# A change to a kernel

A Trainium2 kernel in raw Bass. Each change is traced through the code before it is run; then its result is given, and at the end why.

## The inputs

The reference program's inputs, by name, type and shape:

~~~text
L0_attn_x: float32 [16, 256, 256]
L0_attn_w_q_down: float32 [192, 256]
L0_attn_q_norm_w: float32 [192]
L0_attn_w_q_nope: float32 [2048, 192]
L0_attn_w_q_rope: float32 [1024, 192]
L0_attn_w_kv_down: float32 [64, 256]
L0_attn_kv_norm_w: float32 [64]
L0_attn_w_k_nope: float32 [2048, 64]
L0_attn_w_v_up: float32 [2048, 64]
L0_attn_w_k_rope: float32 [64, 256]
L0_attn_w_o: float32 [256, 2048]
L0_ffn_up_kernel: float32 [256, 1024]
L0_ffn_up_bias: float32 [1024]
L0_ffn_down_kernel: float32 [1024, 256]
L0_ffn_down_bias: float32 [256]
~~~

## The kernel

This version passes the check below. Parts that the changes do not touch are left out, as marked.

~~~python
import math
from contextlib import ExitStack
import concourse.bass as bass
from concourse import mybir
F32, F16, BF16, I32 = mybir.dt.float32, mybir.dt.float16, mybir.dt.bfloat16, mybir.dt.int32
ALU, ACT, AX = mybir.AluOpType, mybir.ActivationFunctionType, mybir.AxisListType
P = 128
B, S, HID = 16, 256, 256
NH, NOPE, ROPE, VD = 16, 128, 64, 128
QC, KVC, FF = 192, 64, 1024
HD = KVC + ROPE
QT = S // P
CT = HID // P
QB = QC - P
QUAD = 4
NQ = NH // QUAD
PAIRS = NH // 2
FT = FF // P
BLOCK = 32
DOWN = QC + KVC + ROPE
SCALE = (NOPE + ROPE) ** -0.5
LN_EPS, RMS_EPS = 1e-5, 1e-6
UP = 64.0
WMAX = 2.0 ** 7
PLIFT = 2.0 ** 14
# ... lines 26 to 48 stand in the diff
    ([("blocks", 0), ("wo", 0)], [("abs", 0), ("wo", 1)]),
    ([("n", 0)], [("wo", 2)]),
    ([("wo", 3), ("levels", 0)], [("n", 1)]),
    ([("wo", 4), ("levels", 1)], [("wo", 5)]),
    ([("n", 2), ("levels", 2)], [("wo", 6)]),
    ([("wo", 7), ("values", 0)], [("n", 3)]),
# ... lines 55 to 57 left out
    ([("blocks", 1)], [("abs", 1), ("nscale", 0)]),
    ([("levels", 3)], []),
    ([("levels", 4)], []),
    ([("levels", 5)], [("values", 1)]),
# ... lines 62 to 74 stand in the diff
    def __init__(self, const, pair=None):
        self.const, self.pair, self.parity = const, pair, const % 2
    def plus(self, d):
        return Batch(self.const + d, self.pair)
    def at(self, per, extra):
        v = per * self.const + extra
# ... lines 81 to 86 stand in the diff
    eng.wait_ge(sem, value)
def build(nc, x, w_q_down, q_norm_w, w_q_nope, w_q_rope, w_kv_down, kv_norm_w, w_k_nope, w_v_up,
          w_k_rope, w_o, up_kernel, up_bias, down_kernel, down_bias, rope_table, out):
    ctx = ExitStack()
    with ctx:
# ... lines 92 to 103 left out
        n_hi = sb("n_hi", [P, PAIRS, HID], F16)
        n_lo = sb("n_lo", [P, PAIRS, HID], F16)
        up_q = sb("up_q", [P, CT, FF], BF16)
        dn_q = sb("dn_q", [P, FT, HID], BF16)
        ub = sb("ub", [P, FT])
        db = sb("db", [P, HID])
# ... lines 110 to 112 left out
        xf = sb("xf", [P, QT, HID])
        xb = sb("xb", [P, QT, HID])
# ... lines 115 to 119 left out
        xn = sb("xn", [P, QT, HID])
        xT = sb("xT", [P, CT, S])
# ... lines 122 to 136 left out
        qtok = [sb(f"qtok{i}", [P, QUAD, HD]) for i in range(4)]
        qr = [sb(f"qr{i}", [P, 2, QUAD, ROPE]) for i in range(2)]
# ... lines 139 to 145 left out
        x1 = sb("x1", [P, QT, HID])
        x1b = sb("x1b", [P, QT, HID])
        x2n = sb("x2n", [P, QT, HID])
# ... lines 149 to 155 left out
        ob = sb("ob", [P, QT, HID])
        late = sb("late", [P, 10240])
        q_hi0, q_lo0 = sb("q_hi0", [P, NH, S], F16), sb("q_lo0", [P, NH, S], F16)
        def carve(at, n, dt=F32):
            a = late[:, at:at + n]
            return a if dt is F32 else a.bitcast(dt)
# ... lines 162 to 164 left out
        ot_hi = carve(6144, 1024, F16).rearrange("p (j s) -> p j s", j=PAIRS)
        ot_lo = carve(7168, 1024, F16).rearrange("p (j s) -> p j s", j=PAIRS)
        g_hi = carve(8192, 1024, F16).rearrange("p (f s) -> p f s", f=FT)
        g_lo = carve(9216, 1024, F16).rearrange("p (f s) -> p f s", f=FT)
# ... lines 169 to 193 left out
        bank = [ctx.enter_context(nc.psum_tensor(f"bank{i}", [P, 512], F32)) for i in range(8)]
        l_bank, t_bank, o_bank, f_bank, b_bank = bank[0:2], bank[2:4], bank[4], bank[5:7], bank[7]
# ... lines 196 to 216 left out
        back_filled, back_act, back_dve = sem("back_filled"), sem("back_act"), sem("back_dve")
# ... lines 218 to 238 left out
        def prep_bank(i):
            return prep_banks[i % 6] if i < early else b_bank
# ... lines 241 to 246 left out
        def prep_free(pe, i):
            if before(i) is not None:
                pe.wait_ge(prep_act if prep[before(i)][2] == "act" else prep_dve, prep_count(before(i)))
        def front_bank(n, j):
            return f_bank[(NF * n.parity + FRONT.index(j)) % 2]
        def free_front(pe, n, j):
            k = FRONT.index(j) - 2
            m = n if k >= 0 else n.plus(-1)
            if m.pair is None and m.const < 0:
                return
            old = FRONT[k]
            if old[0] in ACT_LAST:
                pe.wait_ge(front_act, m.at(NF, FRONT.index(old) + 1))
            else:
                pe.wait_ge(front_dve, m.at(NFD, FRONT_DVE.index(old) + 1))
        def free_back(pe, n, j):
            k = BACK.index(j) - 1
            m = n if k >= 0 else n.plus(-1)
            if m.pair is None and m.const < 0:
                pe.wait_ge(prep_act, prep_count(len(prep) - 1))
                return
            old = BACK[k]
            if old[0] in ACT_LAST:
                pe.wait_ge(back_act, m.at(NBA, BACK_ACT.index(old) + 1))
            else:
                pe.wait_ge(back_dve, m.at(NBD, BACK_DVE.index(old) + 1))
# ... lines 273 to 279 left out
        def tok(t):
            return slice(t * P, (t + 1) * P)
# ... lines 282 to 284 left out
        def _(sp):
# ... lines 286 to 288 left out
            def dram(a, n):
                if n.pair is None:
                    return a[n.const]
                return a[bass.ds(n.pair * 2 + n.const, 1)].rearrange("o p t c -> p (o t) c")
            def load_back(n):
                wait(sp, x1_ready, n.at(1, 0))
                sp.dma_start(xb[:], dram(xr, n)).then_inc(xb_loaded, 16)
            def store(n):
                sp.wait_ge(ob_ready, n.at(1, 1))
                sp.dma_start(dram(outr, n), ob[:]).then_inc(stored, 16)
# ... lines 299 to 315 left out
            load_front(Batch(1))
            sp.wait_ge(prep_filled, prep_at["upT", 3] + 1)
            sp.dma_start(w_nat.rearrange("p (m d) -> p m d", m=FT),
                         down_kernel.rearrange("(m p) d -> p m d", p=P)).then_inc(dn_loaded, 16)
# ... lines 320 to 339 stand in the diff
            pool.memset(ident[:], 0.0).then_inc(ident_zeroed, 1)
            pool.wait_ge(ident_zeroed, 1)
            pool.affine_select(out=ident[:], in_=ident[:], compare_op=ALU.not_equal, fill=1.0, base=0,
                               pattern=[[-1, P]], channel_multiplier=1).then_inc(ident_made, 1)
# ... lines 344 to 349 left out
            def prep_task(j):
                kind, k = j
                if kind == "bound":
                    maximum(2)
                elif kind == "nscale":
                    maximum(3)
                elif kind == "blocks":
                    pool.wait_ge(blocks_ready, k + 1)
                    pool.tensor_tensor(blocks_of(w_x), blocks_of(w_T), spread(blk[:, 2, :]),
                                       ALU.mult).then_inc(x_scaled, 1)
                    pool.wait_ge(sign_ready, k + 1)
                    pool.tensor_tensor(blocks_of(w_16[:]), blocks_of(w_16[:]), spread(blk[:, 3, :]),
                                       ALU.mult).then_inc(step_ready, 1)
# ... lines 363 to 369 left out
            def task(n, j):
                kind, k = j
                if kind == "ln1" or kind == "ln2":
                    if kind == "ln2":
                        pool.wait_ge(x1_ready, n.at(1, 1))
                        if not n.first():
                            pool.wait_ge(ob_ready, n.at(1, 0))
                        pool.tensor_tensor(x1b[:], x1[:], db[:].unsqueeze(1).to_broadcast([P, QT, HID]),
                                           ALU.add).then_inc(x1b_ready, 1)
                    ln(n, int(kind == "ln2"))
                elif kind == "D":
                    pool.wait_ge(front_act, n.at(NF, FRONT.index(j) + 1))
# ... lines 382 to 394 left out
                elif kind == "Q":
                    pool.wait_ge(front_act, n.at(NF, FRONT.index(j) + 1))
                    q, t, hf = qtok[k % 4][:, :, KVC:HD], k % 2, ROPE // 2
                    cos, sin = rope[:, t, 0, :], rope[:, t, 1, :]
                    pool.tensor_tensor(qr[k % 2][:, 0], q, cos.unsqueeze(1).to_broadcast([P, QUAD, ROPE]),
                                       ALU.mult).then_inc(qr_parts, 1)
                    pool.tensor_tensor(qr[k % 2][:, 1, :, 0:hf], q[:, :, hf:ROPE],
                                       sin[:, 0:hf].unsqueeze(1).to_broadcast([P, QUAD, hf]),
                                       ALU.mult).then_inc(qr_parts, 1)
                    pool.tensor_tensor(qr[k % 2][:, 1, :, hf:ROPE], q[:, :, 0:hf],
                                       sin[:, hf:ROPE].unsqueeze(1).to_broadcast([P, QUAD, hf]),
# ... lines 406 to 408 left out
                elif kind == "up":
                    pool.wait_ge(back_act, n.at(NBA, BACK_ACT.index(j) + 1))
# ... lines 411 to 414 left out
                    pool.tensor_tensor(gw[:], gv[:], gelu_k[:].unsqueeze(1).to_broadcast([P, 2, S]),
                                       ALU.add).then_inc(gw_ready, 1)
                    pool.wait_ge(gw_ready, n.at(4, k + 1))
                    pool.tensor_tensor(gz[:], gw[:], u, ALU.mult).then_inc(gz_ready, 1)
# ... lines 419 to 456 stand in the diff
            act.dma_start(qn_b, q_norm_w[P:QC].unsqueeze(1)).then_inc(norms_loaded, 16)
            act.dma_start(kvn_r[:], kv_norm_w.unsqueeze(0).to_broadcast([P, KVC])).then_inc(norms_loaded, 16)
            act.dma_start(kvn_c[0:KVC], kv_norm_w.unsqueeze(1)).then_inc(norms_loaded, 16)
            act.dma_start(kvn_c[KVC:P], kv_norm_w.unsqueeze(1)).then_inc(norms_loaded, 16)
            act.dma_start(rope[:], rope_table.rearrange("(t p) w c -> p t w c", p=P)).then_inc(rope_loaded, 16)
            act.dma_start(ub_n[:], up_bias.rearrange("(f p) -> f p", p=P)).then_inc(vec_loaded, 16)
            act.dma_start(db[:], down_bias.unsqueeze(0).to_broadcast([P, HID])).then_inc(vec_loaded, 16)
            act.wait_ge(ident_made, 1)
            act.activation(ident16[:], ident[:], ACT.Copy).then_inc(ident16_made, 1)
            def read_out(kind, k):
# ... lines 467 to 471 left out
                elif kind == "ub":
                    ins = act.activation(ub[:], src[:, 0:FT], ACT.Copy)
                elif kind == "wo":
                    ins = act.activation(woT[:, k % 2].rearrange("p h c -> p (h c)"), src[:], ACT.Copy)
                elif kind == "n":
                    if k == 0:
                        act.wait_ge(norms_loaded, 16 * 5)
                    ins = act.activation(nf[:, 2 * k:2 * k + 2, :].rearrange("p j c -> p (j c)"), src[:],
                                         ACT.Copy, scale=kvn_c)
# ... lines 481 to 484 left out
                else:
                    ins = act.activation(dn_q[:, 4 * k:4 * k + 4, :].rearrange("p f d -> p (f d)"),
                                         src[:].bitcast(BF16), ACT.Copy)
                ins.then_inc(prep_act, 1)
            def prep_task(j):
                kind, k = j
                if kind in PREP_ROLES:
                    read_out(kind, k)
                elif kind == "abs":
                    act.wait_ge(prep_act, prep_count(prep_at["upT" if k == 0 else "dnT", 3]))
                    if k:
                        act.wait_ge(prep_filled, prep_at["upB", CT - 1] + 1)
                    act.activation(w_16[:], w_T, ACT.Sign).then_inc(sign_ready, 1)
                    act.wait_ge(x_scaled, k + 1)
                    act.activation(w_x, w_x, ACT.Abs).then_inc(x_abs, 1)
            def task(n, j):
                kind, k = j
                if kind in ("xT", "D", "KT", "cT", "Q", "QT"):
                    src = front_bank(n, j)
                    act.wait_ge(front_filled, n.at(NF, FRONT.index(j) + 1))
                    if kind == "xT":
                        act.activation(xT[:], src[:].rearrange("p (m s) -> p m s", m=CT),
                                       ACT.Copy).then_inc(front_act, 1)
                    elif kind == "D":
                        act.activation(sq[:, k, 0:QC], src[:, 0:QC], ACT.Square, scale=QC ** -0.5,
                                       accum_out=ssq[:, k, 0:1])
                        act.activation(sq[:, k, QC:QC + KVC], src[:, QC:QC + KVC], ACT.Square, scale=KVC ** -0.5,
                                       accum_out=ssq[:, k, 1:2])
                        act.activation(raw[:, k, :], src[:, 0:DOWN], ACT.Copy).then_inc(front_act, 1)
                    elif kind == "KT":
                        act.activation(k_hi[n.parity][:], src[:, 0:S], ACT.Copy,
                                       scale=UP).then_inc(front_act, 1)
                    elif kind == "cT":
                        act.activation(ca_hi[:], src[:, 0:S], ACT.Copy, scale=UP)
                        act.activation(cb[0:QB, :], src[0:QB, S:2 * S], ACT.Copy,
                                       scale=UP).then_inc(front_act, 1)
                    elif kind == "Q":
                        act.activation(qtok[k % 4][:].rearrange("p h c -> p (h c)"), src[:],
                                       ACT.Copy).then_inc(front_act, 1)
                    else:
                        g, t = k // 2, k % 2
                        act.activation(q_hi[n.parity][:, QUAD * g:QUAD * g + QUAD, tok(t)],
                                       src[:].rearrange("p (h s) -> p h s", h=QUAD),
                                       ACT.Copy, scale=1.0 / UP).then_inc(front_act, 1)
                elif kind in ("OT", "x2T", "up"):
                    act.wait_ge(back_filled, n.at(NB_, BACK.index(j) + 1))
                    if kind == "OT":
                        t, half = k % 2, k // 2
                        act.activation(ot_hi[:, 4 * half:4 * half + 4, tok(t)],
                                       b_bank[:].rearrange("p (j s) -> p j s", j=4),
                                       ACT.Copy, scale=1.0 / PLIFT).then_inc(back_act, 1)
                    elif kind == "x2T":
                        act.activation(x2_hi[:], b_bank[:].rearrange("p (m s) -> p m s", m=CT), ACT.Copy,
                                       scale=UP).then_inc(back_act, 1)
                    else:
                        if k >= 2:
                            act.wait_ge(g_ready, n.at(4, k - 1))
                        for i in range(2):
                            last = act.activation(gu[k % 2][:, i, :], b_bank[:, S * i:S * (i + 1)],
                                                  ACT.Identity, scale=1.0 / UP,
                                                  bias=ub[:, 2 * k + i:2 * k + i + 1])
                        last.then_inc(back_act, 1)
                elif kind == "gelu":
                    act.wait_ge(gz_ready, n.at(4, k + 1))
                    wait(act, g_ready, n.at(4, k))
                    act.activation(gt[:], gz[:], ACT.Tanh, scale=GELU_C * GELU_A).then_inc(gt_ready, 1)
            def exps(n, h):
                act.wait_ge(bias_ready, n.at(NH, h + 1))
                wait(act, probsT_ready, n.at(NH, h - 1))
                for t in range(QT):
                    last = act.activation(pr[h % 2][:, t, :], l_bank[h % 2][:, S * t:S * (t + 1)], ACT.Exp,
                                          scale=inv_s, bias=ebias[:, h % 2, t:t + 1],
                                          accum_out=rsum[:, h, t:t + 1])
                last.then_inc(probs_ready, 1)
            def pt_high(n, h):
                act.wait_ge(probsT_ready, n.at(NH, h + 1))
                wait(act, pv_done, n.at(NH, h - 1))
                act.activation(pt_hi[h % 2][:].rearrange("p k s -> p (k s)"), t_bank[h % 2][:],
                               ACT.Copy, scale=PLIFT).then_inc(pt_hi_ready, 1)
            def split_high(g):
                cols = slice(512 * g, 512 * (g + 1))
                if g == 0:
                    act.wait_ge(w_scaled, 1)
                act.activation(wa_hi[:, cols], flat(wf_a)[:, cols], ACT.Copy, scale=s_w)
                act.activation(wb_hh[0:QB, cols], flat(wf_b)[0:QB, cols], ACT.Copy, scale=s_w[0:QB])
                act.activation(wb_hh[QB:P, cols], flat(wf_b)[0:QB, cols], ACT.Copy,
# ... lines 571 to 614 stand in the diff
            def step(ins):
                steps[0] += 1
                ins.then_inc(prep_step, 1)
# ... lines 618 to 642 left out
            def products():
# ... lines 644 to 647 left out
                for i, (kind, k, who) in enumerate(prep):
# ... lines 649 to 679 left out
            def prep_task(j):
# ... lines 681 to 720 left out
                elif kind == "nscale":
# ... lines 722 to 728 left out
                    low(flat(n_lo[:]), flat(nf), flat(n_hi[:]), s_n).then_inc(n_split, 1)
# ... lines 730 to 741 left out
            def task(n, j):
# ... lines 743 to 748 left out
                elif kind in ("KT", "cT", "QT"):
                    dve.wait_ge(front_act, n.at(NF, FRONT.index(j) + 1))
# ... lines 751 to 753 left out
                    elif kind == "cT":
                        low(cb[QB:P, :], src[0:QB, S:2 * S], cb[0:QB, :], UP)
                        low(ca_lo[:], src[:, 0:S], ca_hi[:], UP).then_inc(front_dve, 1)
                    else:
                        g, t = k // 2, k % 2
                        low(q_lo[n.parity][:, QUAD * g:QUAD * g + QUAD, tok(t)],
                            src[:].rearrange("p (h s) -> p h s", h=QUAD),
                            q_hi[n.parity][:, QUAD * g:QUAD * g + QUAD, tok(t)],
                            1.0 / UP).then_inc(front_dve, 1)
                elif kind == "scale":
# ... lines 764 to 774 left out
                elif kind == "OT":
                    t, half = k % 2, k // 2
                    dve.wait_ge(back_act, n.at(NBA, BACK_ACT.index(j) + 1))
                    hs = slice(4 * half, 4 * half + 4)
                    low(ot_lo[:, hs, tok(t)], b_bank[:].rearrange("p (j s) -> p j s", j=4),
                        ot_hi[:, hs, tok(t)], 1.0 / PLIFT).then_inc(back_dve, 1)
                elif kind == "proj":
                    dve.wait_ge(back_filled, n.at(NB_, BACK.index(j) + 1))
                    dve.wait_ge(xb_loaded, n.at(16, 16))
                    dve.scalar_tensor_tensor(out=x1[:], in0=b_bank[:].rearrange("p (t c) -> p t c", t=QT),
# ... lines 785 to 789 left out
                elif kind == "ln2":
                    ln_apply(n, 1, x1, x2n, x2n_ready)
                elif kind == "x2T":
                    dve.wait_ge(back_act, n.at(NBA, BACK_ACT.index(j) + 1))
                    low(x2_lo[:], b_bank[:].rearrange("p (m s) -> p m s", m=CT), x2_hi[:],
                        UP).then_inc(back_dve, 1)
                elif kind == "split":
# ... lines 797 to 800 left out
                    dve.tensor_scalar(g_hi[:, 2 * k:2 * k + 2, :], gt[:], s_g, None,
                                      ALU.mult).then_inc(g_hi_ready, 1)
                    dve.wait_ge(g_hi_ready, n.at(4, k + 1))
                    low(g_lo[:, 2 * k:2 * k + 2, :], gt[:], g_hi[:, 2 * k:2 * k + 2, :],
                        s_g).then_inc(g_ready, 1)
                elif kind == "down":
                    dve.wait_ge(back_filled, n.at(NB_, BACK.index(j) + 1))
                    dve.wait_ge(x1b_ready, n.at(1, 1))
                    wait(dve, stored, n.at(16, 0))
                    dve.scalar_tensor_tensor(out=ob[:], in0=b_bank[:].rearrange("p (t c) -> p t c", t=QT),
# ... lines 811 to 814 left out
            def maxes(n, h):
                dve.wait_ge(logits_ready, n.at(NH, h + 1))
                dve.tensor_reduce(nmax[:, h % 2, :], l_bank[h % 2][:].rearrange("p (t s) -> p t s", t=QT),
                                  AX.X, ALU.max, negate=True).then_inc(max_found, 1)
                dve.wait_ge(max_found, n.at(NH, h + 1))
                dve.tensor_scalar(ebias[:, h % 2, :], nmax[:, h % 2, :], inv_s, None, ALU.mult).then_inc(bias_ready, 1)
            def pt_low(n, h):
                dve.wait_ge(pt_hi_ready, n.at(NH, h + 1))
                low(pt_lo[h % 2][:].rearrange("p k s -> p (k s)"), t_bank[h % 2][:],
                    pt_hi[h % 2][:].rearrange("p k s -> p (k s)"), PLIFT).then_inc(pt_lo_ready, 1)
            def normalise(n, g):
                hs = slice(QUAD * g, QUAD * g + QUAD)
                dve.wait_ge(pv_done, n.at(NH, QUAD * g + QUAD))
                if g == 0 and not n.first():
                    dve.wait_ge(back_filled, n.at(NB_, 4 - NB_))
                dve.reciprocal(rinv[:, hs, :], rsum[:, hs, :]).then_inc(rinv_ready, 1)
                dve.wait_ge(rinv_ready, n.at(NQ, g + 1))
                dve.tensor_tensor(otok[:, :, hs, :].rearrange("p t h c -> p h t c"),
                                  o_bank[:].rearrange("p (h t c) -> p h t c", h=QUAD, t=QT),
                                  rinv[:, hs, :].unsqueeze(3).to_broadcast([P, QUAD, QT, KVC]),
                                  ALU.mult).then_inc(o_ready, 1)
# ... lines 836 to 888 stand in the diff
                for i, (a, b) in enumerate(terms):
                    last = pe.matmul(out_, a, b, start=(i == 0), stop=(i == len(terms) - 1))
                return last
            pe.wait_ge(ident_made, 1)
            pe.wait_ge(ident16_made, 1)
            def prepare(kind, k):
# ... lines 895 to 897 left out
                if kind == "wd":
# ... lines 899 to 901 left out
                    for r, rows in enumerate((P, P, ROPE)):
                        last = pe.transpose(dst[:, P * r:P * r + rows], wd_n[0:rows, r, tok(k)],
                                            ident[0:rows, 0:rows])
                elif kind in ("ma", "mb"):
                    pe.wait_ge(wq_loaded, 16 * 3)
                    rows, cols = (P, slice(0, P)) if kind == "ma" else (QB, slice(P, QC))
                    for h in range(8):
                        last = pe.matmul(dst[0:rows, KVC * h:KVC * (h + 1)], wqn[:, 8 * k + h, cols],
                                         wkn[:, 8 * k + h, :], start=True, stop=True)
                elif kind in ("ra", "rb"):
                    rows, cols = (P, slice(0, P)) if kind == "ra" else (QB, slice(P, QC))
                    for j in range(4):
                        last = pe.transpose(dst[0:rows, P * j:P * (j + 1)], wqr[:, 4 * k + j, cols], ident[:])
                elif kind == "ub":
                    pe.wait_ge(vec_loaded, 16 * 2)
                    last = pe.transpose(dst[:, 0:FT], ub_n[:], ident[0:FT, 0:FT])
                elif kind == "wo":
                    pe.wait_ge(wo_loaded[k // 2 % 2], 16 * (k // 4 + 1))
                    for h in range(2):
                        for m in range(CT):
                            at = P * (2 * (k % 2) + h)
                            last = pe.transpose(dst[:, HID * h + P * m:HID * h + P * (m + 1)],
                                                wo_n[:, k // 2 % 2, m, at:at + P], ident[:])
                elif kind == "n":
                    pe.wait_ge(prep_act, prep_count(prep_at["wo", 2 * k + 1]))
                    pe.wait_ge(wv_loaded, 16)
                    for j in range(2):
                        for odd in range(2):
                            h = 2 * (2 * k + j) + odd
                            last = pe.matmul(dst[KVC * odd:KVC * (odd + 1), HID * j:HID * (j + 1)],
                                             wvn[:, h, :], woT[:, j, odd, :], start=True, stop=True)
                elif kind == "upT":
                    pe.wait_ge(up_loaded, 16)
                    for f in range(2):
                        for m in range(CT):
                            at = FF * m + P * (2 * k + f)
                            last = pe.transpose(dst[:, HID * f + P * m:HID * f + P * (m + 1)],
                                                w_nat[:, at:at + P], ident[:])
                elif kind == "upB":
                    pe.wait_ge(quantised, 1)
                    for f in range(FT):
                        at = HID * f + P * k
                        last = pe.transpose(dst[:].bitcast(BF16)[:, P * f:P * (f + 1)], w_16[:, at:at + P],
                                            ident16[:])
                elif kind == "dnT":
                    pe.wait_ge(dn_loaded, 16)
                    for f in range(4):
                        at = HID * (4 * (k % 2) + f) + P * (k // 2)
                        last = pe.transpose(dst[:, P * f:P * (f + 1)], w_nat[:, at:at + P], ident[:])
                else:
                    pe.wait_ge(quantised, 2)
                    for f in range(4):
                        for d in range(CT):
                            at = FF * d + P * (4 * k + f)
                            to = HID * f + P * d
                            last = pe.transpose(dst[:].bitcast(BF16)[:, to:to + P], w_16[:, at:at + P],
                                                ident16[:])
                last.then_inc(prep_filled, 1)
            def job(n, j):
                kind, k = j
                if j in FRONT:
                    free_front(pe, n, j)
                    dst = front_bank(n, j)
                    if kind == "xT":
                        pe.wait_ge(xn_ready, n.at(QT, QT))
                        for t in range(QT):
                            for m in range(CT):
                                last = pe.transpose(dst[:, S * m + P * t:S * m + P * (t + 1)],
                                                    xn[:, t, tok(m)], ident[:])
                    elif kind == "D":
                        pe.wait_ge(front_act, n.at(NF, 1))
                        last = pairs(dst[:, 0:DOWN], [(xT[:, m, tok(k)], wdT[:, m, :]) for m in range(CT)])
                    elif kind == "KT":
                        pe.wait_ge(latents_ready, n.at(QT, QT))
                        pe.wait_ge(kr_ready, n.at(QT, QT))
                        for t in range(QT):
                            last = pe.transpose(dst[:, tok(t)], kt[:, t, :], ident[:])
                    elif kind == "cT":
                        for t in range(QT):
                            pe.transpose(dst[:, tok(t)], cq[:, t, 0:P], ident[:])
                            last = pe.transpose(dst[0:QB, S + P * t:S + P * (t + 1)], cq[:, t, P:QC], ident[:])
                    elif kind == "Q":
                        g, t = k // 2, k % 2
                        if k == 0:
                            pe.wait_ge(front_dve, n.at(NFD, FRONT_DVE.index(("cT", 0)) + 1))
                        if n.first() and t == 0:
                            pe.wait_ge(w_split, g + 1)
                        cols = slice(512 * g, 512 * (g + 1))
                        last = pairs(dst[:], [(ca_hi[:, tok(t)], wa_hi[:, cols]),
                                              (ca_hi[:, tok(t)], wa_lo[:, cols]),
                                              (ca_lo[:, tok(t)], wa_hi[:, cols]),
                                              (cb[:, tok(t)], wb_hh[:, cols]),
                                              (cb[0:QB, tok(t)], wb_lo[:, cols])])
                    else:
                        pe.wait_ge(qtok_ready, n.at(8, k + 1))
                        for h in range(QUAD):
# ... lines 998 to 1004 stand in the diff
                            pe.wait_ge(o_ready, n.at(NQ, 2 * half + 2))
                        for i in range(4):
# ... lines 1007 to 1019 stand in the diff
                            for m in range(CT):
                                last = pe.transpose(b_bank[:, S * m + P * t:S * m + P * (t + 1)],
                                                    x2n[:, t, tok(m)], ident[:])
                    elif kind == "up":
                        for i in range(2):
                            f = 2 * k + i
                            last = pairs(b_bank[:, S * i:S * (i + 1)],
                                         [(up_q[:, m, tok(f)], a[:, m, :]) for m in range(CT)
# ... lines 1028 to 1038 stand in the diff
                wait(pe, probs_ready, n.at(NH, h - 1))
                p = n.parity
                for t in range(QT):
                    last = pairs(l_bank[h % 2][:, S * t:S * (t + 1)],
                                 [(q_hi[p][:, h, tok(t)], k_hi[p][:]), (q_hi[p][:, h, tok(t)], k_lo[p][:]),
                                  (q_lo[p][:, h, tok(t)], k_hi[p][:])])
                last.then_inc(logits_ready, 1)
            def transpose_probs(n, h):
                pe.wait_ge(probs_ready, n.at(NH, h + 1))
                wait(pe, pt_lo_ready, n.at(NH, h - 1))
                for t in range(QT):
                    for k in range(QT):
                        last = pe.transpose(t_bank[h % 2][:, S * k + P * t:S * k + P * (t + 1)],
                                            pr[h % 2][:, t, tok(k)], ident[:])
                last.then_inc(probsT_ready, 1)
            def values(n, h):
                pe.wait_ge(pt_lo_ready, n.at(NH, h + 1))
                if h == 0:
                    pe.wait_ge(c_ready, n.at(QT, QT))
                if h % QUAD == 0:
                    wait(pe, o_ready, n.at(NQ, h // QUAD))
                p = n.parity
                for t in range(QT):
                    at = KVC * (2 * (h % QUAD) + t)
                    last = pairs(o_bank[:, at:at + KVC],
                                 [(w[h % 2][:, k, tok(t)], c[p][:, k, :]) for k in range(QT)
                                  for w, c in ((pt_hi, c_hi), (pt_hi, c_lo), (pt_lo, c_hi))])
                last.then_inc(pv_done, 1)
            for k in range(CT):
                prepare("wd", k)
            for j in FRONT[:3]:
                job(Batch(0), j)
            for kind in ("ma", "mb", "ra", "rb"):
# ... lines 1072 to 1108 stand in the diff
def _rope_table():
    import numpy as np
    inv = (np.float32(1.0) / np.power(np.float32(10000.0), np.arange(0, ROPE, 2, dtype=np.float32)
                                      / np.float32(ROPE))).astype(np.float32)
# ... lines 1113 to 1115 left out
def kernel(**inputs):
# ... lines 1117 to 1121 left out
    for name in _NAMES:
        a = np.ascontiguousarray(inputs[name])
        arrays[name + "_in"] = a
        args.append(nc.dram_tensor(name + "_in", a.shape, mybir.dt.from_np(a.dtype), kind="ExternalInput").ap())
    table = _rope_table()
    arrays["rope_table"] = table
    args.append(nc.dram_tensor("rope_table", table.shape, F32, kind="ExternalInput").ap())
    args.append(nc.dram_tensor("out", (B, S, HID), F32, kind="ExternalOutput").ap())
# ... lines 1130 to 1132 left out
~~~

## The check

Each version is built for the chip and then run in the instruction-level simulator with its race detector on. The run must end, and the outputs must be finite and agree with the reference within bounds. A version can fail by a data race, a semaphore race, a deadlock, NaN or inf, wrong values, a read of memory that it has not written, or a refusal by the build. The simulator fills memory that was never written with NaN and refuses most reads of bytes that still belong to an earlier tile.

## Change 1, to the kernel above

~~~diff
--- before.py
+++ after.py
@@ -26,23 +26,24 @@
 GELU_C = math.sqrt(2.0 / math.pi)
 GELU_A = 0.044715
 SLOTS = [
-    ([("OT", 0), ("ln1", 0)], [("OT", 1)]),
-    ([("ln1x", 0)], [("xT", 0)]),
+    ([("OT", 0), ("ln1", 0)], [("QT", 6)]),
+    ([("QT", 7), ("ln1x", 0)], [("OT", 1)]),
+    ([("xT", 0)], []),
     ([("OT", 2)], [("D", 0)]),
-    ([("OT", 3)], [("D", 1), ("scale", 0)]),
-    ([("proj", 0)], [("scale", 1)]),
-    ([("KT", 0), ("ln2", 0)], [("cT", 0)]),
-    ([("Q", 0)], [("x2T", 0)]),
-    ([("Q", 1)], [("up", 0)]),
-    ([("Q", 2)], [("QT", 0)]),
-    ([("up", 1), ("gelu", 0)], [("Q", 3), ("split", 0)]),
-    ([("QT", 1), ("gelu", 1)], [("Q", 4), ("split", 1)]),
-    ([("up", 2)], [("QT", 2)]),
-    ([("Q", 5), ("gelu", 2)], [("up", 3), ("split", 2)]),
-    ([("QT", 3), ("gelu", 3)], [("Q", 6), ("split", 3)]),
-    ([("Q", 7)], [("down", 0), ("QT", 4)]),
-    ([("QT", 5)], [("QT", 6), ("QT", 7)]),
+    ([("D", 1)], [("OT", 3), ("scale", 0)]),
+    ([], [("scale", 1), ("projA", 0)]),
+    ([("KT", 0)], [("proj", 0)]),
+    ([("cT", 0)], [("ln2", 0)]),
+    ([("Q", 0)], [("Q", 1), ("x2T", 0)]),
+    ([("Q", 2)], [("QT", 0), ("up", 0)]),
+    ([("up", 1), ("Q", 3)], [("QT", 1), ("gelu", 0)]),
+    ([("Q", 4), ("split", 0)], [("QT", 2), ("up", 2), ("gelu", 1)]),
+    ([("Q", 5), ("split", 1)], [("up", 3), ("QT", 3), ("gelu", 2)]),
+    ([("Q", 6), ("split", 2)], [("QT", 4), ("gelu", 3)]),
+    ([("Q", 7), ("split", 3)], [("downA", 0)]),
+    ([("QT", 5), ("down", 0)], []),
 ]
+OWN = (("QT", 6), ("QT", 7))
 PREP_SLOTS = [
     ([("upT", 0)], [("upT", 1)]),
     ([("upT", 2)], [("upT", 3)]),
@@ -62,13 +63,16 @@
     ([("dnB", 0)], [("dnB", 1)]),
 ]
 PREP_ROLES = ("upT", "wo", "n", "upB", "dnT", "dnB")
-FRONT = [j for s in SLOTS for part in s for j in part if j[0] in ("xT", "D", "KT", "cT", "Q", "QT")]
+FRONT = [j for s in SLOTS for part in s for j in part
+         if j[0] in ("xT", "D", "KT", "cT", "Q", "QT") and j not in OWN] + list(OWN)
 BACK = [j for s in SLOTS for part in s for j in part if j[0] in ("OT", "proj", "x2T", "up", "down")]
 FRONT_TASKS = ("ln1", "ln1x", "xT", "D", "scale", "KT", "cT", "Q", "QT")
-BACK_TASKS = ("OT", "proj", "ln2", "x2T", "up", "gelu", "split", "down")
+BACK_TASKS = ("OT", "projA", "proj", "ln2", "x2T", "up", "gelu", "split", "downA", "down")
 ACT_LAST = ("xT", "D", "Q", "up")
 FRONT_DVE = [j for j in FRONT if j[0] not in ACT_LAST]
 BACK_ACT = [j for j in BACK if j[0] not in ("proj", "down")]
+_front = [j for s in SLOTS for part in s for j in part if j[0] in FRONT_TASKS and j not in OWN]
+FIRST, THEN = _front[:_front.index(("KT", 0))], _front[_front.index(("KT", 0)):]
 BACK_DVE = [j for j in BACK if j[0] not in ACT_LAST]
 NF, NFD, NB_, NBA, NBD = len(FRONT), len(FRONT_DVE), len(BACK), len(BACK_ACT), len(BACK_DVE)
 class Batch:
@@ -81,6 +85,26 @@
         return v if self.pair is None else self.pair * (2 * per) + v
     def first(self):
         return self.pair is None and self.const == 0
+    def real(self):
+        return self.pair is not None or 0 <= self.const < B
+def part(b, slot, i):
+    if slot < 0:
+        b, slot = b.plus(-1), NH - 1
+    jobs = []
+    if b.pair is None and b.const < 0:
+        return jobs
+    for j in SLOTS[slot][i]:
+        n = b if j in OWN else b.plus(1) if j[0] in FRONT_TASKS else b.plus(-1)
+        if n.real():
+            jobs.append((n, j))
+    return jobs
+def head(b, h):
+    n, h = (b, h) if h >= 0 else (b.plus(-1), h + NH)
+    return (n, h) if n.real() else None
+def preparations(b, slot, i):
+    if slot < 0:
+        b, slot = b.plus(-1), NH - 1
+    return PREP_SLOTS[slot][i] if b.first() else []
 def wait(eng, sem, value):
     if isinstance(value, int) and value <= 0:
         return
@@ -320,20 +344,17 @@
             for k in (2, 3):
                 sp.wait_ge(prep_filled, prep_at["wo", 2 * k - 3] + 1)
                 load_wo(k)
-            def iteration(b, front, back):
-                if front:
+            def iteration(b):
+                if b.plus(1).real():
                     load_front(b.plus(1))
-                if back:
-                    load_back(b.plus(-1))
-                    store(b.plus(-1))
-            iteration(Batch(1), True, True)
+                load_back(b.plus(-1))
+                store(b.plus(-1))
+            iteration(Batch(1))
             with sp.Fori(0, B // 2 - 2) as pair:
-                iteration(Batch(2, pair), True, True)
-                iteration(Batch(3, pair), True, True)
-            iteration(Batch(B - 2), True, True)
-            iteration(Batch(B - 1), False, True)
-            load_back(Batch(B - 1))
-            store(Batch(B - 1))
+                iteration(Batch(2, pair))
+                iteration(Batch(3, pair))
+            for b in range(B - 2, B + 1):
+                iteration(Batch(b))
             sp.wait_ge(stored, 16 * B)
         @block.gpsimd
         def _(pool):
@@ -419,38 +440,26 @@
             maximum(0)
             pool.wait_ge(consts_set, 4)
             pool.wait_ge(rope_loaded, 16)
-            for s in SLOTS[:6]:
-                for j in s[0] + s[1]:
-                    if j[0] in FRONT_TASKS:
-                        task(Batch(0), j)
+            for j in FIRST:
+                task(Batch(0), j)
             maximum(1)
-            for s in SLOTS[6:]:
-                for j in s[0] + s[1]:
-                    if j[0] in FRONT_TASKS:
-                        task(Batch(0), j)
-            def iteration(b, front, back):
-                for h in range(NH):
-                    for i, part in enumerate(SLOTS[h]):
-                        if b.first():
-                            for j in PREP_SLOTS[h][i]:
-                                prep_task(j)
-                        for j in part:
-                            if j[0] in FRONT_TASKS and front:
-                                task(b.plus(1), j)
-                            if j[0] in BACK_TASKS and back:
-                                task(b.plus(-1), j)
+            for j in THEN:
+                task(Batch(0), j)
+            def iteration(b):
+                for slot in range(NH):
+                    for i in range(2):
+                        for j in preparations(b, slot, i):
+                            prep_task(j)
+                        for n, j in part(b, slot, i):
+                            task(n, j)
             pool.wait_ge(vec_loaded, 16 * 2)
-            iteration(Batch(0), True, False)
-            iteration(Batch(1), True, True)
+            iteration(Batch(0))
+            iteration(Batch(1))
             with pool.Fori(0, B // 2 - 2) as pair:
-                iteration(Batch(2, pair), True, True)
-                iteration(Batch(3, pair), True, True)
-            iteration(Batch(B - 2), True, True)
-            iteration(Batch(B - 1), False, True)
-            for s in SLOTS:
-                for j in s[0] + s[1]:
-                    if j[0] in BACK_TASKS:
-                        task(Batch(B - 1), j)
+                iteration(Batch(2, pair))
+                iteration(Batch(3, pair))
+            for b in range(B - 2, B + 1):
+                iteration(Batch(b))
         @block.scalar
         def _(act):
             act.dma_start(qn_a, q_norm_w[0:P].unsqueeze(1)).then_inc(norms_loaded, 16)
@@ -571,44 +580,33 @@
                                scale=s_w[0:QB]).then_inc(w_high, 1)
             for k in range(CT):
                 read_out("wd", k)
-            for s in SLOTS[:6]:
-                for j in s[0] + s[1]:
-                    if j[0] in FRONT_TASKS:
-                        task(Batch(0), j)
+            for j in FIRST:
+                task(Batch(0), j)
             for g in range(NQ):
                 split_high(g)
             read_out("ub", 0)
-            for s in SLOTS[6:]:
-                for j in s[0] + s[1]:
-                    if j[0] in FRONT_TASKS:
-                        task(Batch(0), j)
-            exps(Batch(0), 0)
-            def iteration(b, front, back):
-                for h in range(NH):
-                    if h + 1 < NH or front:
-                        exps(b, h + 1) if h + 1 < NH else exps(b.plus(1), 0)
-                    for i, part in enumerate(SLOTS[h]):
-                        if b.first():
-                            for j in PREP_SLOTS[h][i]:
-                                prep_task(j)
-                        for j in part:
-                            if j[0] in FRONT_TASKS and front:
-                                task(b.plus(1), j)
-                            if j[0] in BACK_TASKS and back:
-                                task(b.plus(-1), j)
-                        if i == 0:
-                            pt_high(b, h)
-            iteration(Batch(0), True, False)
-            iteration(Batch(1), True, True)
+            for j in THEN:
+                task(Batch(0), j)
+            def tasks(b, slot, i):
+                for j in preparations(b, slot, i):
+                    prep_task(j)
+                for n, j in part(b, slot, i):
+                    task(n, j)
+            def iteration(b):
+                for slot in range(NH):
+                    if head(b, slot - 1):
+                        exps(*head(b, slot - 1))
+                    tasks(b, slot - 1, 1)
+                    if head(b, slot - 2):
+                        pt_high(*head(b, slot - 2))
+                    tasks(b, slot, 0)
+            iteration(Batch(0))
+            iteration(Batch(1))
             with act.Fori(0, B // 2 - 2) as pair:
-                iteration(Batch(2, pair), True, True)
-                iteration(Batch(3, pair), True, True)
-            iteration(Batch(B - 2), True, True)
-            iteration(Batch(B - 1), False, True)
-            for s in SLOTS:
-                for j in s[0] + s[1]:
-                    if j[0] in BACK_TASKS:
-                        task(Batch(B - 1), j)
+                iteration(Batch(2, pair))
+                iteration(Batch(3, pair))
+            for b in range(B - 2, B + 1):
+                iteration(Batch(b))
         @block.vector
         def _(dve):
             steps = [0]
@@ -836,53 +834,35 @@
             for j in (("ln1", 0), ("ln1x", 0)):
                 task(Batch(0), j)
             products()
-            for s in SLOTS[2:6]:
-                for j in s[0] + s[1]:
-                    if j[0] in FRONT_TASKS:
-                        task(Batch(0), j)
+            for j in FIRST[2:]:
+                task(Batch(0), j)
             for g in range(NQ):
                 split_low(g)
-            for s in SLOTS[6:]:
-                for j in s[0] + s[1]:
-                    if j[0] in FRONT_TASKS:
-                        task(Batch(0), j)
-            maxes(Batch(0), 0)
-            def iteration(b, front, back):
-                for h in range(NH):
-                    if h + 1 < NH or front:
-                        maxes(b, h + 1) if h + 1 < NH else maxes(b.plus(1), 0)
-                    if h == 1 and back:
-                        normalise(b.plus(-1), NQ - 1)
-                    if h % QUAD == 1 and h > QUAD:
-                        normalise(b, h // QUAD - 1)
-                    for i in range(2):
-                        late = SLOTS[h][0] if i else SLOTS[h - 1][1]
-                        if b.first():
-                            for j in PREP_SLOTS[h][i]:
-                                prep_task(j)
-                        if h or i:
-                            for j in late:
-                                if j[0] in FRONT_TASKS and front:
-                                    task(b.plus(1), j)
-                                if j[0] in BACK_TASKS and back:
-                                    task(b.plus(-1), j)
-                        elif back:
-                            for j in late:
-                                task(b, j)
-                        if i:
-                            pt_low(b, h)
-            iteration(Batch(0), True, False)
-            iteration(Batch(1), True, True)
+            for j in THEN:
+                task(Batch(0), j)
+            def tasks(b, slot, i):
+                for j in preparations(b, slot, i):
+                    prep_task(j)
+                for n, j in part(b, slot, i):
+                    task(n, j)
+            def iteration(b):
+                for slot in range(NH):
+                    tasks(b, slot - 1, 0)
+                    if head(b, slot):
+                        maxes(*head(b, slot))
+                    if head(b, slot - 3) and slot % QUAD == 2:
+                        n, h = head(b, slot - 3)
+                        normalise(n, h // QUAD)
+                    if head(b, slot - 2):
+                        pt_low(*head(b, slot - 2))
+                    tasks(b, slot - 1, 1)
+            iteration(Batch(0))
+            iteration(Batch(1))
             with dve.Fori(0, B // 2 - 2) as pair:
-                iteration(Batch(2, pair), True, True)
-                iteration(Batch(3, pair), True, True)
-            iteration(Batch(B - 2), True, True)
-            iteration(Batch(B - 1), False, True)
-            normalise(Batch(B - 1), NQ - 1)
-            for s in SLOTS:
-                for j in s[0] + s[1]:
-                    if j[0] in BACK_TASKS:
-                        task(Batch(B - 1), j)
+                iteration(Batch(2, pair))
+                iteration(Batch(3, pair))
+            for b in range(B - 2, B + 1):
+                iteration(Batch(b))
         @block.tensor
         def _(pe):
             def pairs(out_, terms):
@@ -998,7 +978,10 @@
                             last = pe.transpose(dst[:, tok(h)], qtok[k % 4][:, h, :], ident[:])
                     last.then_inc(front_filled, 1)
                 else:
-                    free_back(pe, n, j)
+                    if kind in ("projA", "downA"):
+                        free_back(pe, n, (kind[:4], 0))
+                    elif kind not in ("proj", "down"):
+                        free_back(pe, n, j)
                     if kind == "OT":
                         t, half = k % 2, k // 2
                         if t == 0:
@@ -1007,13 +990,13 @@
                             h = 8 * half + 2 * i
                             last = pe.transpose(b_bank[:, tok(i)],
                                                 otok[:, t, h:h + 2, :].rearrange("p h c -> p (h c)"), ident[:])
-                    elif kind == "proj":
+                    elif kind in ("projA", "proj"):
                         if n.first():
                             pe.wait_ge(n_split, 1)
-                        for t in range(QT):
-                            last = pairs(b_bank[:, HID * t:HID * (t + 1)],
-                                         [(a[:, i, tok(t)], w[:, i, :]) for i in range(PAIRS)
-                                          for a, w in ((ot_hi, n_hi), (ot_hi, n_lo), (ot_lo, n_hi))])
+                        t = int(kind == "proj")
+                        last = pairs(b_bank[:, HID * t:HID * (t + 1)],
+                                     [(a[:, i, tok(t)], w[:, i, :]) for i in range(PAIRS)
+                                      for a, w in ((ot_hi, n_hi), (ot_hi, n_lo), (ot_lo, n_hi))])
                     elif kind == "x2T":
                         pe.wait_ge(x2n_ready, n.at(QT, QT))
                         for t in range(QT):
@@ -1028,11 +1011,12 @@
                                           for a in (x2_hi, x2_lo)])
                     else:
                         pe.wait_ge(g_ready, n.at(4, 4))
-                        for t in range(QT):
-                            last = pairs(b_bank[:, HID * t:HID * (t + 1)],
-                                         [(a[:, f, tok(t)], dn_q[:, f, :]) for f in range(FT)
-                                          for a in (g_hi, g_lo)])
-                    last.then_inc(back_filled, 1)
+                        t = int(kind == "down")
+                        last = pairs(b_bank[:, HID * t:HID * (t + 1)],
+                                     [(a[:, f, tok(t)], dn_q[:, f, :]) for f in range(FT)
+                                      for a in (g_hi, g_lo)])
+                    if kind not in ("projA", "downA"):
+                        last.then_inc(back_filled, 1)
             def logits(n, h):
                 if h % QUAD == 0:
                     pe.wait_ge(front_dve, n.at(NFD, FRONT_DVE.index(("QT", 2 * (h // QUAD) + 1)) + 1))
@@ -1072,37 +1056,32 @@
                 for k in range(2):
                     prepare(kind, k)
             prepare("ub", 0)
-            for j in FRONT[3:]:
+            for j in FRONT[3:-len(OWN)]:
                 job(Batch(0), j)
-            logits(Batch(0), 0)
-            def iteration(b, front, back):
-                for h in range(NH):
-                    if h + 1 < NH or front:
-                        logits(b, h + 1) if h + 1 < NH else logits(b.plus(1), 0)
-                    for i, part in enumerate(SLOTS[h]):
-                        if b.first():
-                            for kind, k in PREP_SLOTS[h][i]:
-                                if kind in PREP_ROLES:
-                                    prepare(kind, k)
-                        for j in part:
-                            if j in FRONT and front:
-                                job(b.plus(1), j)
-                            if j in BACK and back:
-                                job(b.plus(-1), j)
-                        if i == 0:
-                            transpose_probs(b, h)
-                    if h or back:
-                        values(b, h - 1) if h else values(b.plus(-1), NH - 1)
-            iteration(Batch(0), True, False)
-            iteration(Batch(1), True, True)
+            def jobs(b, slot, i):
+                for kind, k in preparations(b, slot, i):
+                    if kind in PREP_ROLES:
+                        prepare(kind, k)
+                for n, j in part(b, slot, i):
+                    if j in FRONT + BACK or j[0] in ("projA", "downA"):
+                        job(n, j)
+            def iteration(b):
+                for slot in range(NH):
+                    if head(b, slot - 3):
+                        values(*head(b, slot - 3))
+                    if head(b, slot):
+                        logits(*head(b, slot))
+                    jobs(b, slot, 0)
+                    if head(b, slot - 1):
+                        transpose_probs(*head(b, slot - 1))
+                    jobs(b, slot, 1)
+            iteration(Batch(0))
+            iteration(Batch(1))
             with pe.Fori(0, B // 2 - 2) as pair:
-                iteration(Batch(2, pair), True, True)
-                iteration(Batch(3, pair), True, True)
-            iteration(Batch(B - 2), True, True)
-            iteration(Batch(B - 1), False, True)
-            values(Batch(B - 1), NH - 1)
-            for j in BACK:
-                job(Batch(B - 1), j)
+                iteration(Batch(2, pair))
+                iteration(Batch(3, pair))
+            for b in range(B - 2, B + 1):
+                iteration(Batch(b))
 _NAMES = ["L0_attn_x", "L0_attn_w_q_down", "L0_attn_q_norm_w", "L0_attn_w_q_nope", "L0_attn_w_q_rope",
           "L0_attn_w_kv_down", "L0_attn_kv_norm_w", "L0_attn_w_k_nope", "L0_attn_w_v_up", "L0_attn_w_k_rope",
           "L0_attn_w_o", "L0_ffn_up_kernel", "L0_ffn_up_bias", "L0_ffn_down_kernel", "L0_ffn_down_bias"]
~~~

### Trace

1. The diff, in order.
- `SLOTS` is reordered over 16 slots. `projA` and `downA` appear; `QT 6` and `QT 7` become `OWN`.
- `FRONT` puts `OWN` last; `_front` gives `FIRST` and `THEN`; `BACK_TASKS` grows.
- `real`, `part`, `head` and `preparations` map (batch, slot) to work, with slot -1 meaning slot 15 of the batch before.
- SP: `iteration(b)` for `load_front`, `load_back` and `store`, with the tail `range(B - 2, B + 1)`.
- Pool: the prologue and loop use `part(b, slot, i)`.
- ACT: `exps` lags one slot, `pt_high` two, part 1 one slot.
- DVE: both parts lag one slot, `pt_low` two, `normalise` three.
- PE: `values` lags three, `transpose_probs` one; `b_bank` halves are filled by `projA`/`proj` and `downA`/`down`, and only the second increments `back_filled`.

2. Front banks. `FRONT` is xT, D0, D1, KT, cT, Q0, Q1, Q2, QT0, Q3, QT1, Q4, QT2, Q5, QT3, Q6, QT4, Q7, QT5, QT6, QT7: NF = 21. PE runs batch 0's first three, then `FRONT[3:-len(OWN)]`, then QT6(0) at slot 0 part 1, QT7(0) at slot 1 part 0, and xT(1) at slot 2. That matches list order, and 21 is odd, so `(NF * n.parity + index) % 2` keeps alternating from one batch to the next. xT(1) has index 0, so k = -2 and it waits for QT6(0) on `front_dve`. The bank protocol holds.

3. Can `qtok[k % 4]` be overwritten before its QT job? Q4 comes at slot 11 part 0, after QT0 at slot 9. Q5 at 12 follows QT1 at 10, Q6 at 13 follows QT2 at 11, and Q7 at 14 follows QT3 at 12. Q2(b+1) at slot 9 follows QT6(b) at slot 0. ACT writes only after `front_filled` of the new Q, which PE reaches after the old QT; the Trainium skill's TensorE page says matmuls complete in program order. The reads are protected.

4. Head pipeline buffers. `logits(h)` waits `probs_ready` at h-1, hence `exps(h-2)`, before `l_bank[h % 2]` is refilled. `exps` waits `probsT_ready` at h-1 for `pr`. `transpose_probs` waits `pt_lo_ready` at h-1 for `t_bank`. `pt_high` waits `pv_done` at h-1. `values` at h % 4 == 0 waits `o_ready`. All use head counts rather than loop position, so the longer lag does not open them.

5. Does c of parity p get overwritten while `values(b-1, 15)` still reads it? That job is PE's first at slot 2 of b. DVE reaches scale0(b+1) at slot 5 (part 1 of slot 4). Before it, at slot 2, `normalise(b-1, 3)` waits `pv_done` at 16 heads. The order is given.

6. `b_bank` halves. `projA` calls `free_back` for proj, so it waits for OT3 on `back_dve`; then KT goes to `f_bank` and `proj` fills columns 256:512. DVE reads after the increment on the second half. `downA` waits for up3 on `back_act`, then `down` fills the second half. No other `b_bank` job lies between them in either case.

7. Mid-loop circular waits, DVE lagging. PE slot 14 part 1 `downA` waits `g_ready` 4. split3 is slot 14 part 0, run by DVE at the start of its slot 15, before `maxes(15)`. DVE's slot 14 needs logits 14 (PE, before `downA`), `pv_done` 12 (`values(11)`, first in PE slot 14) and `pt_hi` 12 (transposed in PE slot 13). ACT runs gelu3 in its slot 15 after `exps(14)`, and that needs only `maxes(14)`. No cycle arises.
KT at PE slot 6 waits scale1, DVE slot 6's end; DVE there needs logits 6 and `values(3)`, both earlier on PE. No cycle either.
up2 on ACT (its slot 12) waits `g_ready` 1 from split0, first on DVE at slot 12, after gelu0 in ACT slot 11. This also closes.

8. Preparations. At b = 1, slot 0, `preparations(b, -1, i)` turns to Batch(0) slot 15, so ACT still does the last one. The first OT0 waits `prep_act` at `prep_count(len(prep) - 1)`, and ACT does dnB1 in `tasks(b, -1, 1)` after an `exps` that does not depend on OT0. PE's dnB0 waits `quantised` 2; values1 lies before it and DVE reaches it at slot 15's end. The middle of `PREP_SLOTS` is left out in places; nothing printed there closes a cycle.

9. The tail, engine by engine. Iterations run are 0, 1, then 2 to 13 by the pair loop, then 14, 15, 16. Back work of batch n belongs to b = n + 1, so batch 15's is b = 16.
- PE handles slot 15 part 0 in its own slot: `down(15)` is issued at b = 16, slot 15. Present.
- Pool likewise covers slots 0 to 15 directly.
- ACT runs `tasks(b, slot, 0)` for 0 to 15 and part 1 up to slot 14. `SLOTS[15][1]` is empty, so nothing is missed.
- DVE runs `tasks(b, slot - 1, 0)` and `tasks(b, slot - 1, 1)`. For b = 16 the pairs are (16, -1) to (16, 14).

10. Which DVE jobs are at (16, 15, 0)? `SLOTS[15]` is `([("QT", 5), ("down", 0)], [])`. QT5 would be for batch 17, not real. `down` is for batch 15 and real. Does (16, -1, 0) supply it? `part` makes b = 15, slot = 15 and yields n = 14: `down(14)`. By count: `down(0)` runs on DVE at iteration 2, `down(12)` in 14, `down(13)` in 15, `down(14)` in 16. `down(15)` would need iteration 17. `range(B - 2, B + 1)` ends at 16, and `@block.tensor` follows directly with no trailing call. The removed block ran all `BACK_TASKS` for `Batch(B - 1)` on DVE; nothing replaces that last one.

11. Consequence. DVE `down` is what writes `ob[:]`; its final lines are left out, but the `ob` producer is there and SP's `store` waits `sp.wait_ge(ob_ready, n.at(1, 1))`. For n = 15 the needed value is 16. Fifteen runs of `down` give 15. SP's last `iteration(Batch(16))` performs `load_back(15)`, then stops at that wait. `stored` stays at 16 * 15 = 240 while `sp.wait_ge(stored, 16 * B)` wants 256. PE, ACT, Pool and DVE finish their streams, so nobody can raise `ob_ready`.

12. Could an earlier wait stop first? Pool's ln2(15) needs `ob_ready` 15, supplied by `down(14)` at DVE iteration 16 slot 0. `down(14)` needs `stored` 16 * 14, given by store(13). Everything before the last store can proceed.

13. Weighing: no unordered access was found in the rearranged pipeline. The missing DVE `down(15)` is certain on every schedule and leaves SP waiting for ever on `ob_ready` 16. The forecast is a hang at the end of the run.

Verdict before the run: it deadlocks (chance of passing: 3 in 100).

### Result

The version deadlocked.

~~~text
DeadlockException: Deadlock detected!
simulate(): machine quiescent with 5 timeline(s) still parked — deadlock:
  The program has branches, so an instruction said to be still to come may never run.
  Core 0: SP is stuck at I-142 (DMACopy, kernel.py:322): ob_ready (Sem178) is 15 and must be >= 16. Everything found on this core that adds to it has run; DVE I-4044 (TensorScalarPtr, kernel.py:808) is the last in program order.
  Core 0: DVE is stuck at I-8792 (EventSemaphore, just after kernel.py:618): barrier_Pool_Activation_PE_DVE_SP_release (Sem97) is 0 and must be >= 1. PL I-8797 (EventSemaphore) would add 4, but comes 1 instruction after I-8796, where PL is stuck.
  Core 0: PE is stuck at I-8790 (EventSemaphore, just after kernel.py:870): barrier_Pool_Activation_PE_DVE_SP_release (Sem97) is 0 and must be >= 1. PL I-8797 (EventSemaphore) would add 4, but comes 1 instruction after I-8796, where PL is stuck.
  Core 0: ACT is stuck at I-8788 (EventSemaphore, just after kernel.py:559): barrier_Pool_Activation_PE_DVE_SP_release (Sem97) is 0 and must be >= 1. PL I-8797 (EventSemaphore) would add 4, but comes 1 instruction after I-8796, where PL is stuck.
  Core 0: PL is stuck at I-8796 (EventSemaphore, just after kernel.py:439): barrier_Pool_Activation_PE_DVE_SP_gather (Sem96) is 3 and must be >= 4. SP I-8793 (Drain, just after kernel.py:322) would add 1, but comes 2 instructions after I-142, where SP is stuck.
~~~

## Trying a fix

Step 10 found this fault: SP's store of batch 15 waits at I-142 for `ob_ready` 16, while DVE's I-4044 stands at 15 increments. The four barrier entries follow from SP. DVE must still run part 0 of slot 15 in `Batch(B)`, which yields only `down(15)`.

~~~diff
--- before.py
+++ after.py
@@ -864,4 +864,5 @@
             for b in range(B - 2, B + 1):
                 iteration(Batch(b))
+            tasks(Batch(B), NH - 1, 0)
         @block.tensor
         def _(pe):
~~~

For `Batch(16)`, `part` drops QT5 because batch 17 is not real and keeps `down` for batch 15; `preparations` is empty. PE issues that fill in its own slot 15, and `stored` 240 comes from the store of batch 14, so `ob_ready` reaches 16 and `stored` 256. No head or earlier task runs twice. The remaining risk is a race or wrong values that the hang hid, in lines left out; that weighs little. Chance of passing: 86 in 100.

The patched version passed the check.

The run confirms the cure: with `down` of batch 15 run by the added call, the patched version passes, though it was not run on a chip. The 15 increments are the count of `ob_ready`, not of I-4044 alone, which is only the last in program order of the instructions that add to it. The added call brings only the waits inside `down` itself and gives up nothing of the new pipeline; it only makes DVE end with one task outside `iteration`. ACT and DVE have the same lag on part 1, harmless here because `SLOTS[15][1]` is empty.

## Why change 1 failed

The rule comes from the code: an engine that runs a slot's work one slot late finds the last slot's work only in the next iteration, so after the final iteration that slot must be empty of final-batch work or be reached by one more call or iteration. Before the change, DVE's closing loop over `SLOTS` ran every one of `BACK_TASKS` for `Batch(B - 1)`. A chip would hang too, since no instruction can supply the missing increment; the Trainium skill's "Debugging Trainium Hangs" names unsatisfiable semaphore waits as a cause.

The trace in hindsight. The forecast was right, by the true cause. Step 10 decided it by running the lagged DVE index at b = 16, and step 11 gave the exact count that the message prints.

Step 7 is false in "ACT runs gelu3 in its slot 15 after `exps(14)`, and that needs only `maxes(14)`": `("gelu", 3)` stands in slot 13, part 1, so `tasks(b, slot - 1, 1)` runs it in ACT slot 14, after `exps` of head 13, which needs `maxes` of head 13. The conclusion of no cycle there survives.

Step 1 is false where it says that Pool's prologue uses `part(b, slot, i)`: the prologue loops over `FIRST` and `THEN` with `task(Batch(0), j)`, and only `iteration` calls `part`. The forecast does not rest on it.

The message settles step 12: SP reached the last store, so nothing stopped earlier. Step 8 rested partly on left-out `PREP_SLOTS` rows; that run got past them. The pass of the patched version shows that the hang hid no second fault that the check can see.

To carry over. When a software pipeline lags an engine by a slot and explicit tail calls are folded into one extra iteration, run that engine's last iteration by hand and check that work placed in the final slot is still reached for the last batch.
